# A change to a kernel

A Trainium2 kernel in raw Bass. Each change is traced through the code before it is run; then its result is given, and at the end why.

## The inputs

The reference program's inputs, by name, type and shape:

~~~text
x: float32 [16, 128, 256]
ctx_1024: float32 [16, 128, 256]
mask_Bx1xS2_ik1: int32 [16, 1, 128]
L0_ffn_in_proj_w: float32 [4, 768, 256]
L0_ffn_in_proj_b: float32 [4, 768]
L0_ffn_out_proj_w: float32 [4, 256, 256]
L0_ffn_out_proj_b: float32 [4, 256]
L0_ffn_ln1_w: float32 [4, 256]
L0_ffn_ln1_b: float32 [4, 256]
L0_ffn_lin1_w: float32 [4, 1024, 256]
L0_ffn_lin1_b: float32 [4, 1024]
L0_ffn_lin2_w: float32 [4, 256, 1024]
L0_ffn_lin2_b: float32 [4, 256]
L0_ffn_ln2_w: float32 [4, 256]
L0_ffn_ln2_b: float32 [4, 256]
L0_ffn_gate_w: float32 [4, 256]
L0_ffn_gate_b: float32 [4]
L1_xattn_Wq: float32 [256, 256]
L1_xattn_bq: float32 [256]
L1_xattn_Wk: float32 [256, 256]
L1_xattn_bk: float32 [256]
L1_xattn_Wv: float32 [256, 256]
L1_xattn_bv: float32 [256]
L1_xattn_Wo: float32 [256, 256]
L1_xattn_bo: float32 [256]
L1_ffn_index_b: int32 [512]
L1_ffn_index_t: int32 [512]
L1_ffn_sw1: float32 [128, 256]
L1_ffn_sb1: float32 [128]
L1_ffn_sw2: float32 [128, 256]
L1_ffn_sb2: float32 [128]
L1_ffn_sw3: float32 [256, 128]
L1_ffn_sb3: float32 [256]
L1_ffn_s_ln_g: float32 [128]
L1_ffn_s_ln_b: float32 [128]
L1_ffn_sg_w: float32 [1, 256]
L1_ffn_sg_b: float32 [1]
L1_ffn_eg_w: float32 [8, 256]
L1_ffn_eg_b: float32 [8]
L1_ffn_exp_bias: float32 [8]
L1_ffn_ew1: float32 [8, 128, 256]
L1_ffn_eb1: float32 [8, 128]
L1_ffn_ew2: float32 [8, 128, 256]
L1_ffn_eb2: float32 [8, 128]
L1_ffn_ew3: float32 [8, 256, 128]
L1_ffn_eb3: float32 [8, 256]
L1_ffn_sel_ln_g: float32 [128]
L1_ffn_sel_ln_b: float32 [128]
~~~

## The kernel

This version passes the check below. Parts that the changes do not touch are left out, as marked.

~~~python
import concourse.bass as bass
from concourse import mybir
from contextlib import ExitStack
B, S, D = 16, 128, 256
KC = D // 128
H, HD = 16, 16
E, TOPK = 4, 2
DFF = 1024
FC = DFF // 128
EM, HM, M = 8, 128, 512
MT = M // 128
UNITS = B * TOPK
# ... lines 13 to 21 left out
W_CAUS = KC * 4 * D
T_E12, T_E3 = 0, KC * EM * 2 * HM
T_ALL = T_E3 + EM * D
TCHUNKS = 12
TCH = T_ALL // TCHUNKS
V_QKV, V_OUT, V_L2, V_G1, V_B1, V_G2, V_B2 = 0, 768, 1024, 1280, 1536, 1792, 2048
V_EXP = 2304
V_ALL = E * V_EXP
VC_V, VC_O, VC_SG, VC_SB, VC_ALL = 0, 256, 512, 640, 768
U_EG, U_EB, U_GB, U_XB = 0, 128, 256, 265
U_ALL = U_XB + EM
R_STAGE, R_TVEC, R_COMB = 512, 512 + 2 * TCH, V_EXP + 512
R_FIN = R_COMB + MT * 3 * D
LOOP_B, LOOP_B_END = 4, 28
LOOP_C, LOOP_C_END = 4, 12
C_ID, C_ME, C_MO, C_RNK4, C_ID4, C_RNK8, C_M, C_HALF, C_EPS = 0, 128, 129, 130, 134, 138, 146, 150, 151
C_ALL = 152
# ... lines 39 to 49 left out
def norm_of(u):
    k = prep_of(u)
    return None if k is None else (k, k % B)
stats_of = norm_of
def attends(n):
    return not isinstance(n, int) or n >= 0
def causal(n):
    return isinstance(n, int) and n >= UNITS
# ... lines 58 to 61 left out
def encoder_kernel(nc, x_d, ctx_d, mask_d, w_d, wc_d, vec_d, vc_d, b1_d, gw_d, gb_d, sw_d, sv_d, tw_d, tvec_d, tg_d, tb_d,
# ... lines 63 to 66 left out
    AX = mybir.AxisListType
    ds = bass.ds
    stack = ExitStack()
    with stack:
        def sb(name, shape, dt=f32):
            return stack.enter_context(nc.sbuf_tensor(name, shape, dt))
        ps = stack.enter_context(nc.psum_tensor("ps", [128, 8, 512], f32))
# ... lines 74 to 76 left out
        vec = sb("vec", [128, V_ALL])
        b1hl = sb("b1hl", [128, B_ALL], bf16)
        cst = sb("cst", [128, C_ALL])
# ... lines 80 to 86 left out
        chosen = sb("chosen", [128, UNITS], i32)
# ... lines 88 to 99 left out
        pT = sb("pT", [128, H, 128])
# ... lines 101 to 116 left out
        t2 = sb("t2", [128, D])
        y2 = sb("y2", [128, D])
        st = sb("st", [128, 4, 6])
        mv = sb("mv", [128, 4, 2])
        rs = sb("rs", [128, 4, 1])
        junk = sb("junk", [128, 3])
# ... lines 123 to 131 left out
        vc = stage[:, :, :].rearrange("p a w -> p (a w)")[:, W_CAUS:W_CAUS + VC_ALL]
        tstage = vec[:, R_STAGE:R_STAGE + 2 * TCH].rearrange("p (a w) -> p a w", a=2)
        tvec = vec[:, R_TVEC:R_TVEC + U_ALL]
        acc, fin = x1b, x1
# ... lines 136 to 145 left out
        row_i, row_f, pos = rows[:, 0:2, :].bitcast(i32), rows[:, 2:4, :], rows[:, 4, :]
        row_tmp, row_flat, row_key = rows[:, 5, :], rows[:, 6, :], rows[:, 7, :]
        finD = vec[:, R_FIN:R_FIN + MT * D]
        idx_i = sb("idx_i", [128, 2, MT], i32)
        def sem(name):
            return stack.enter_context(nc.semaphore(name))
# ... lines 152 to 181 left out
        c_ctx, sw_in, sw_hi, sw_ready, sv_in, tw_in0, tw_in1, tw_hi, tw_lo, s_comb, s_shared, s_out = (
            sem("c_" + n) for n in ("ctx", "sw_in", "sw_hi", "sw_ready", "sv_in", "tw_in0", "tw_in1", "tw_hi", "tw_lo",
# ... lines 184 to 188 left out
        tg_in, tb_in, idx_in, row_in, tg_hi, tg_split, d_gidx, d_sidx, d_idx, d_gather, d_gshared, d_chain, d_fin, d_out = (
            sem("d_" + n) for n in ("tg_in", "tb_in", "idx_in", "row_in", "tg_hi", "tg_split", "gidx", "sidx", "idx", "gather", "gshared",
                                    "chain", "fin", "out"))
        d_xT, d_xhi, d_xsplit, d_gl, d_gb, d_ge, d_sel, d_diff, d_we, d_oT, d_oTs = (
            x1T_psum, x1T_hi, x1T_split, h_a, h_b, hh_a, hh_b, hl_a, hl_b, ff_psum, res2)
        d_bc, d_ohb, d_xm, d_h, d_e, d_var, d_veps, d_rstd, d_gn, d_gg, d_z, d_zT, d_zhi, d_zsplit, d_zm, d_o = (
            l1_stats, l1_var, l1_veps, l1_rstd, l1_xn, l2_var, l2_veps, l2_rstd, l2_xn, l2_g, l1_g, x1_ready, x1b_ready,
            l2_stats, y2_ready, x_acc)
        A1, D1 = B + 1, UNITS + 1
        tg = sb("tg", [128, KC, EM + 1])
        tg_h = sb("tg_h", [128, KC, EM + 1], bf16)
        tg_l = sb("tg_l", [128, KC, EM + 1], bf16)
        tb = v[0:EM, :, :].rearrange("p h k -> p (h k)")
        ids = sb("ids", [128, 10, MT])
        gidx = sb("gidx", [128, MT], i32)
        sidx = sb("sidx", [128, MT], i32)
# ... lines 205 to 211 stand in the diff
        free += MT * EM * 128
        xm = w_hi[:, free:free + 2 * EM * 2 * KC * 128].rearrange("p (a e c k) -> p a e c k", a=2, e=EM, k=128)
        free += 2 * EM * 2 * KC * 128
        zm = w_hi[:, free:free + 2 * EM * 2 * 128].rearrange("p (a e c k) -> p a e c k", a=2, e=EM, k=128)
        xT = w_lo[:, T_ALL:T_ALL + MT * 2 * KC * 128].rearrange("p (t c k) -> p t c k", t=MT, k=128)
        zT = w_lo[:, T_ALL + 2048:T_ALL + 2560].rearrange("p (a c k) -> p a c k", a=2, k=128)
# ... lines 218 to 232 left out
        block = stack.enter_context(nc.Block())
        @block.sync
        def _(sp):
            sp.dma_start(x[:, 0:2 * D], x_d[:, 0:2 * D]).then_inc(x_in0, 16)
            sp.dma_start(cst[:, :], cst_d).then_inc(cst_in, 16)
# ... lines 238 to 240 left out
            sp.dma_start(mask_i, mask_d.broadcast_to([128, B * S])).then_inc(mask_in, 16)
# ... lines 242 to 247 left out
            sp.dma_start(idx_i[:, 0, :], ib_d).then_inc(idx_in, 16)
            sp.dma_start(idx_i[:, 1, :], it_d).then_inc(idx_in, 16)
            sp.dma_start(gw[:, :, :], gw_d).then_inc(gw_in, 16)
            sp.dma_start(gate_b[:, :], gb_d.broadcast_to([128, E])).then_inc(gw_in, 16)
            for c0, width, rows_f in b1f:
                sp.dma_start(rows_f, b1_d[:, c0:c0 + width]).then_inc(b1_in, 16)
            sp.dma_start(s12_raw, sw_d[:, 0:KC * 2 * HM]).then_inc(sw_in, 16)
            sp.dma_start(s3_raw, sw_d[:, KC * 2 * HM:]).then_inc(sw_in, 16)
            sp.dma_start(s12_bias, sv_d[:, 0:D].broadcast_to([128, D])).then_inc(sv_in, 16)
            sp.dma_start(s3_bias, sv_d[:, D:2 * D].broadcast_to([128, D])).then_inc(sv_in, 16)
            sp.wait_ge(cst_ready, 1)
            def bias_rows(e):
                sp.dma_start(vec[:, ds(e * V_EXP + 2 * D, V_EXP - 2 * D)],
                             vec_d[:, ds(e * V_EXP + 2 * D, V_EXP - 2 * D)].broadcast_to([128, V_EXP - 2 * D])).then_inc(vec_in, 16)
# ... lines 262 to 280 left out
            sp.dma_start(vc, vc_d.broadcast_to([128, VC_ALL])).then_inc(vc_in, 16)
            sp.wait_ge(a_x, B)
            sp.dma_start(ctxc[:, :], ctx_d[:, 0:D]).then_inc(c_ctx, 16)
            def next_weights(c, j):
                sp.wait_ge(tw_lo, c - 1)
# ... lines 286 to 289 left out
            def put_tokens(b):
                sp.wait_ge(s_y, b + A1)
                sp.dma_start(comb_d[ds(b * S, S), 0:D], x[:, ds(b * D, D)]).then_inc(s_comb, 16)
                sp.dma_start(comb_d[ds(b * S, S), D:2 * D], t1[:, :]).then_inc(s_comb, 16)
            def put_shared(b):
                sp.wait_ge(s_sum, b + A1)
                sp.dma_start(shared_d[ds(b * S, S), :], acc[:, :]).then_inc(s_shared, 16)
                sp.dma_start(out[ds(b * S, S), :], fin[:, :]).then_inc(s_out, 16)
# ... lines 298 to 303 left out
            sp.wait_ge(y2_ready, UNITS)
            sp.dma_start(tstage[:, 0, :], tw_d[:, 0:TCH]).then_inc(tw_in0, 16)
            sp.dma_start(tstage[:, 1, :], tw_d[:, TCH:2 * TCH]).then_inc(tw_in1, 16)
            sp.dma_start(tvec, tvec_d.broadcast_to([128, U_ALL])).then_inc(tvec_in, 16)
# ... lines 308 to 310 left out
            sp.dma_start(row_i[:, 0, :], ibr_d.broadcast_to([128, M])).then_inc(row_in, 16)
            sp.dma_start(row_i[:, 1, :], itr_d.broadcast_to([128, M])).then_inc(row_in, 16)
            sp.dma_start(pos, pos_d.broadcast_to([128, M])).then_inc(row_in, 16)
            with sp.Fori(LOOP_C // 2, LOOP_C_END // 2) as i:
                for j in range(2):
                    put_tokens(i * 2 + (j - 1) if j else (i - 1) * 2 + 1)
                    put_shared((i - 2) * 2 + j)
                    next_context(i * 2 + (j + 3))
                    next_weights((i - 1) * 2 + j, j)
            for b in range(LOOP_C_END, B + 4):
                if served(b - 1):
                    put_tokens(b - 1)
                put_shared(b - 4)
                if served(b + 3):
                    next_context(b + 3)
                if b - 2 < TCHUNKS:
                    next_weights(b - 2, b % 2)
            sp.wait_ge(oT_psum, UNITS + B)
            sp.dma_start(tb, tb_d).then_inc(tb_in, 16)
            sp.wait_ge(s_comb, 16 * 2 * B)
            sp.wait_ge(s_shared, 16 * (B + 1))
            sp.wait_ge(s_out, 16 * (B + 1))
            sp.wait_ge(d_out, 16 * MT)
        @block.tensor
        def _(pe):
            mm = nc.tensor.matmul
            def transposed(src, bank, c0, n):
                for j in range(n):
# ... lines 339 to 524 left out
            def sh_z(b):
                pe.wait_ge(s_z, b + A1)
                transposed(lambda c: h[:, 512:512 + HM], 6, 256, 1).then_inc(s_zT, 1)
            def sh_out(b, follows):
                pe.wait_ge(s_zsplit, b + A1)
                pe.wait_ge(s_hb, follows + A1)
                split_products(ps[:, 7, 0:D], lambda c: hh[:, 0, :], lambda c: hl[:, 0, :],
                               lambda c: s3_hi, lambda c: s3_lo, 1).then_inc(s_o, 1)
# ... lines 533 to 535 left out
            def block(n, slot, ex, km, kp, fetch=None):
# ... lines 537 to 570 left out
            def block_c(b, slot, ex=None):
# ... lines 572 to 629 left out
            engines = [mybir.EngineType.PE]
# ... lines 631 to 636 left out
            with pe.Fori(LOOP_B // 2, LOOP_B_END // 2) as i:
                held = carried()
                def fetch():
                    _, new = nc.values_load_multi_w_load_instructions(
# ... lines 641 to 651 left out
            for n in range(LOOP_B_END, UNITS + 1):
                if n == UNITS - 1:
                    pe.wait_ge(wc_ready, 1)
                block(n, n % 2, lambda j: late(n + j), batch_of(n + 1), prep_of(n + 2))
            for b in range(1, LOOP_C):
                block_c(b, b % 2, late(UNITS - 1)[0] if b == 1 else None)
# ... lines 658 to 690 stand in the diff
            def chosen_products(dst, bias, t, masked, chunks, w0, stride):
                mm(dst, ohT[:, 128 * t:128 * t + 128], bias, start=True, stop=False)
                for e in range(EM):
                    for c in range(chunks):
                        w = slice(w0 + c * stride + D * e, w0 + c * stride + D * e + D)
                        mm(dst, masked[:, e, c, :], w_hi[:, w], start=False, stop=False)
# ... lines 697 to 699 left out
            def chosen_hidden(t):
                pe.wait_ge(d_xm, D1 + t)
                chosen_products(ps[:, t % 2, 0:2 * HM], tb[:, 0:2 * HM], t, xm[:, t % 2], KC, T_E12,
                                EM * 2 * HM).then_inc(d_h, 1)
            def chosen_z(t):
                pe.wait_ge(d_z, D1 + t)
# ... lines 706 to 717 stand in the diff
        @block.scalar
        def _(act):
            A = nc.scalar.activation
            def copy(dst, src):
                return nc.scalar.copy(dst, src)
            act.wait_ge(cst_in, 16)
            copy(identb[:, :], ident)
            def pair(i):
                n = [i * 2 + (j + 1) for j in range(2)]
                for j in range(2):
                    act.wait_ge(a_T, n[j])
                    copy(yca_hi[j][:, 0:4, :], ps[:, 4 * j, :].rearrange("p (c k) -> p c k", k=128)).then_inc(a_hi, 1)
                act.wait_ge(w_in0, i * 16 + 16)
                copy(w_hi[:, ds(i * (2 * WCH), WCH)], stage[:, 0, :]).then_inc(w_hi_ready, 1)
# ... lines 732 to 735 left out
                for j in range(2):
                    act.wait_ge(a_pT, n[j])
                    copy(h[:, 512 + 128 * j:640 + 128 * j], ps[:, 4 * j + 2, 0:128]).then_inc(a_pTs, 1)
                act.wait_ge(w_in1, i * 16 + 16)
                copy(w_hi[:, ds(i * (2 * WCH) + WCH, WCH)], stage[:, 1, :]).then_inc(w_hi_ready, 1)
            pair(0)
            act.wait_ge(kst_in, 16)
            copy(kst[:, :], kraw).then_inc(cst_ready, 1)
# ... lines 744 to 752 left out
            copy(wc_hi, wc_raw).then_inc(wc_hi_ready, 1)
            act.wait_ge(sw_in, 32)
            copy(s12_hi, s12_raw).then_inc(sw_hi, 1)
            copy(s3_hi, s3_raw).then_inc(sw_hi, 1)
            act.wait_ge(g_dve, 2)
            A(gl[:, 2, :], gl[:, 1, :], ACT.Exp).then_inc(g_exp, 1)
            def prep(k, n):
                act.wait_ge(yT_psum, k + 1)
                copy(ycT_hi[:, 0:n, :], ps[:, 4, 0:128 * n].rearrange("p (c k) -> p c k", k=128)).then_inc(yT_hi, 1)
# ... lines 762 to 789 left out
            def block(n, kp):
                m, f = n + 1, n - 1
                if attends(n):
                    exps(n)
                qk_hi(m)
                if attends(n):
                    o_evict(n)
                if encodes(f):
                    x1_hi(f)
                if attends(n):
                    oo(n)
                if encodes(f):
                    relu(f, 1)
                shift(m)
                if kp is not None:
                    prep(kp, 2 * KC if isinstance(kp, int) and kp >= B else KC)
                if encodes(f):
                    relu(f, 0)
            def tw(c, turn, j):
                act.wait_ge(tw_in1 if j else tw_in0, turn * 16)
                copy(w_hi[:, ds(c * TCH, TCH)], tstage[:, j, :]).then_inc(tw_hi, 1)
            def sh_y(b):
                act.wait_ge(s_yT, b + A1)
                copy(xh[:, :, :], ps[:, 6, 0:D].rearrange("p (c k) -> p c k", k=128)).then_inc(s_yhi, 1)
            def sh_e(b):
# ... lines 815 to 817 left out
                A(sde[:, 0:HM], h[:, 0:HM], ACT.Exp, scale=-1.0).then_inc(s_e, 1)
            def sh_zhi(b):
                act.wait_ge(s_zT, b + A1)
                copy(hh[:, 0, :], ps[:, 6, 256:256 + HM]).then_inc(s_zhi, 1)
            def block_c(b, weights=None):
                n, m = b + UNITS, b + (UNITS + 1)
                if served(b):
                    exps(n)
                if served(b + 1):
                    qk_hi(m)
                if served(b):
                    o_evict(n)
                if served(b - 1):
                    sh_y(b - 1)
                if weights is not None:
                    tw(*weights)
                if served(b):
                    oo(n)
                if served(b + 1):
                    shift(m)
                if served(b - 3):
                    sh_zhi(b - 3)
                if served(b + 2):
                    prep(b + (B + 2), 2 * KC)
                if served(b - 1):
                    sh_e(b - 1)
# ... lines 844 to 846 left out
            with act.Fori(LOOP_B // 2, LOOP_B_END // 2) as i:
                block(i * 2, i + 1)
                block(i * 2 + 1, None)
            for n in range(LOOP_B_END, UNITS + 1):
                block(n, prep_of(n + 2))
            for b in range(1, LOOP_C):
                block_c(b)
# ... lines 854 to 860 stand in the diff
            copy(tg_h[:, :, :], tg[:, :, :]).then_inc(tg_hi, 1)
            for i in range(2):
                act.wait_ge(d_xT, D1 + i)
                copy(xT[:, 2 * i:2 * i + 2, 0:KC, :],
# ... lines 865 to 878 stand in the diff
                A(de[:, HM * (t % 2):HM * (t % 2) + HM], ps[:, t % 2, 0:HM], ACT.Exp, scale=-1.0).then_inc(d_e, 1)
            def z_hi(t):
                act.wait_ge(d_zT, D1 + t)
                copy(zT[:, t % 2, 0, :], ps[:, 4 + t % 2, 0:HM]).then_inc(d_zhi, 1)
            for step, t in ((choice, 0), (choice, 1), (choice, 2), (hidden_exp, 0), (choice, 3), (hidden_exp, 1),
# ... lines 884 to 886 left out
        def _(dve):
            tt, ts, stt, cp = (nc.vector.tensor_tensor, nc.vector.tensor_scalar, nc.vector.scalar_tensor_tensor,
                               nc.vector.tensor_copy)
            def stats(src, i, n, done_stats, done_var):
                nc.vector.memset(junk[:, 0:1], 0.0)
                nc.vector.bn_stats(st[:, i, :], src).then_inc(done_stats, 1)
                dve.wait_ge(done_stats, n + 1)
                nc.vector.memset(junk[:, 1:2], 0.0)
                nc.vector.bn_aggr(mv[:, i, :], st[:, i, :]).then_inc(done_var, 1)
            def normalized(dst, src, i):
                return ts(dst, src, mv[:, i, 0:1], rs[:, i, :], ALU.subtract, ALU.mult)
            nc.vector.memset(ones[:, :], 1.0).then_inc(ones_ready, 1)
            nc.vector.memset(junk[:, 0:1], 0.0).then_inc(s_shared, 16)
            nc.vector.memset(junk[:, 1:2], 0.0).then_inc(s_out, 16)
            dve.wait_ge(s_shared, 16)
# ... lines 902 to 908 left out
            def pair_tokens(i):
                for j in range(2):
                    dve.wait_ge(a_rstd, i * 2 + (j + 1))
                    normalized(ya[j][:, :], tokens_of(i)[j], j).then_inc(a_q, 1)
                for j in range(2):
                    m01, neg = h[:, 256 * j:256 * j + S], h[:, 256 * j + S:256 * j + 2 * S]
                    mi = mask_i[:, ds(i * (2 * S) + j * S, S)]
                    ts(m01, mi, 0.0, None, ALU.not_equal).then_inc(a_m01, 1)
                    dve.wait_ge(a_m01, i * 2 + (j + 1))
                    ts(neg, m01, 1.0, -NEG / SCALE_A, ALU.subtract, ALU.mult).then_inc(a_neg, 1)
            def gate_tokens(i):
                for j in range(2):
                    dve.wait_ge(a_grstd, i * 2 + (j + 1))
                    normalized(tg2[j][:, :], tokens_of(i)[j], 2 + j).then_inc(a_g, 1)
            def gate_means(i):
                for j in range(2):
                    dve.wait_ge(a_gm, i * 2 + (j + 1))
                    ts(gmean[:, :, ds(i * 2 + j, 1)], ps[:, 4 * j + 3, 0:KC].rearrange("p (c o) -> p c o", o=1), 1.0 / S,
                       None, ALU.mult).then_inc(a_gmean, 1)
# ... lines 928 to 1040 left out
            def y_stats_of(xb, k):
                stats(xb, 0, k, y_stats, y_var)
            def y_of(xb, k, used):
                dve.wait_ge(y_rstd, k + 1)
                if used is not None:
                    dve.wait_ge(yT_psum, k)
                    dve.wait_ge(ybo_ready, used)
                normalized(y[:, :], xb, 0).then_inc(y_ready, 1)
            def y_low(k, n):
                dve.wait_ge(yT_hi, k + 1)
                tt(ycT_lo[:, 0:n, :], ps[:, 4, 0:128 * n].rearrange("p (c k) -> p c k", k=128), ycT_hi[:, 0:n, :],
                   ALU.subtract).then_inc(yT_ready, 1)
# ... lines 1053 to 1122 left out
            def bias_of(u):
                return vec[:, ds(dve.value_load(chosen[0:1, ds(u, 1)], min_val=0, max_val=E - 1) * V_EXP + (V_QKV + 2 * D), D)]
            def at(b):
                return x[:, ds(b * D, D)]
# ... lines 1127 to 1130 left out
            def block(n, slot, bias_m, add_b, ks, kp):
# ... lines 1132 to 1170 left out
            def stats_c(b):
                dve.wait_ge(res1, b + (UNITS + 1))
                stats(at(b), 1, b + B, s_stats, s_var)
            def sh_y(b):
# ... lines 1175 to 1178 left out
                normalized(t1[:, :], at(b), 1).then_inc(s_y, 1)
# ... lines 1180 to 1183 left out
            def sh_bias(b):
                dve.wait_ge(s_h, b + A1)
                tt(h[:, 0:2 * HM], ps[:, 7, 256:256 + 2 * HM], s12_bias, ALU.add).then_inc(s_hb, 1)
            def sh_silu(b):
                dve.wait_ge(s_e, b + A1)
                ts(sde[:, HM:2 * HM], sde[:, 0:HM], 1.0, None, ALU.add).then_inc(s_e1, 1)
                dve.wait_ge(s_e1, b + A1)
                nc.vector.reciprocal(sde[:, 0:HM], sde[:, HM:2 * HM]).then_inc(s_r, 1)
                dve.wait_ge(s_r, b + A1)
                tt(h[:, 2 * HM:3 * HM], h[:, 0:HM], sde[:, 0:HM], ALU.mult).then_inc(s_a, 1)
            def sh_gate(b):
                dve.wait_ge(s_a, b + A1)
                if not isinstance(b, int) or b > 0:
                    dve.wait_ge(s_gn, b + (A1 - 1))
                tt(h[:, 3 * HM:4 * HM], h[:, 2 * HM:3 * HM], h[:, HM:2 * HM], ALU.mult).then_inc(s_g, 1)
            def sh_gstats(b):
                dve.wait_ge(s_g, b + A1)
                stats(h[:, 3 * HM:4 * HM], 3, b + B, s_gst, s_gvar)
            def sh_gnorm(b):
                dve.wait_ge(s_grs, b + A1)
                if not isinstance(b, int) or b > 0:
                    dve.wait_ge(s_gg, b + (A1 - 1))
                normalized(h[:, 640:640 + HM], h[:, 3 * HM:4 * HM], 3).then_inc(s_gn, 1)
            def sh_zlow(b):
                dve.wait_ge(s_zhi, b + A1)
                tt(hl[:, 0, :], ps[:, 6, 256:256 + HM], hh[:, 0, :], ALU.subtract).then_inc(s_zsplit, 1)
            def sh_sum(b):
# ... lines 1211 to 1217 stand in the diff
                    h_low(rest - 2, 1)
                    h_low(rest - 2, 0)
                if served(b - 1):
                    stats_c(b - 1)
                if served(b + 3):
                    y_stats_of(at(b + 3), b + (B + 3))
                if served(b - 2):
# ... lines 1225 to 1230 stand in the diff
                    norm2(rest - 3)
                if served(b - 3):
                    sh_gnorm(b - 3)
                if served(b + 1):
                    bias_v(m, 1 - slot, vc[:, VC_V:VC_V + D])
                    qk_low(m)
# ... lines 1237 to 1255 left out
                if served(b - 3):
                    sh_zlow(b - 3)
                if served(b):
                    x3(n, b, slot)
                if served(b - 1):
                    sh_bias(b - 1)
                if served(b + 2):
# ... lines 1263 to 1292 stand in the diff
                ins.then_inc(d_idx, 1)
                dve.wait_ge(d_idx, links[0])
            def rows_of(src_b, src_t, fb, ft, tmp, flat, key):
                for src, f, size in ((src_b, fb, B), (src_t, ft, S)):
                    i_link(cp(f, src))
                    i_link(ts(tmp, f, 0.0, float(size), ALU.is_lt, ALU.mult))
                    i_link(tt(f, f, tmp, ALU.add))
                i_link(ts(tmp, fb, 0.0, None, ALU.is_lt))
                i_link(ts(flat, fb, float(B - 1), None, ALU.is_gt))
                i_link(tt(tmp, tmp, flat, ALU.add))
                i_link(ts(flat, ft, 0.0, None, ALU.is_lt))
                i_link(tt(tmp, tmp, flat, ALU.add))
                i_link(ts(flat, ft, float(S - 1), None, ALU.is_gt))
                i_link(tt(tmp, tmp, flat, ALU.add))
                i_link(ts(key, tmp, float(4 * B * S), None, ALU.mult))
                i_link(ts(fb, fb, 0.0, float(B - 1), ALU.max, ALU.min))
                i_link(ts(ft, ft, 0.0, float(S - 1), ALU.max, ALU.min))
# ... lines 1310 to 1321 stand in the diff
            for i in range(2):
# ... lines 1323 to 1328 stand in the diff
                ins.then_inc(d_chain, 1)
                dve.wait_ge(d_chain, step[0])
            def per_token(k):
                return dsm[:, k, :].rearrange("p (t o) -> p t o", o=1).broadcast_to([128, MT, EM])
            def const_t(c0, n, src):
# ... lines 1334 to 1340 stand in the diff
            link(tt(dg[:, 4, :, 0:EM], dg[:, 3, :, 1:EM + 1], const_t(U_XB, EM, tvec), ALU.add))
            link(nc.vector.tensor_reduce(dsm[:, 0, :], dg[:, 4, :, 0:EM], AX.X, ALU.max))
            link(tt(dg[:, 5, :, 0:EM], dg[:, 4, :, 0:EM], per_token(0), ALU.is_equal))
            link(tt(dg[:, 6, :, 0:EM], dg[:, 5, :, 0:EM], const_t(C_RNK8, EM, cst), ALU.mult))
# ... lines 1345 to 1353 stand in the diff
            link(ts(dsm[:, 5, :], dsm[:, 4, :], -1.0, 1.0, ALU.mult, ALU.add))
            def mask_tokens(t):
                dve.wait_ge(d_ohb, D1 + t)
                if t >= 2:
                    dve.wait_ge(d_h, D1 + t - 2)
                oh = ohb[:, t, :, :].rearrange("p e (o k) -> p e o k", o=1)
                tt(xm[:, t % 2], xT[:, t, :, :].rearrange("p (o c) k -> p o c k", o=1).broadcast_to([128, EM, 2 * KC, 128]),
                   oh.broadcast_to([128, EM, 2 * KC, 128]), ALU.mult).then_inc(d_xm, 1)
# ... lines 1362 to 1376 stand in the diff
                dve.wait_ge(d_zsplit, D1 + t)
                oh = ohb[:, t, :, :].rearrange("p e (o k) -> p e o k", o=1)
# ... lines 1379 to 1385 stand in the diff
                         comb[:, t * 3 * D:t * 3 * D + D], ALU.mult, ALU.add))
# ... lines 1387 to 1412 stand in the diff
            def rstd(i, n, var, veps, done):
                pool.wait_ge(var, n)
                tt(rs[:, i, :], mv[:, i, 1:2], cst[:, C_EPS:C_EPS + 1], ALU.add).then_inc(veps, 1)
                pool.wait_ge(veps, n)
                tt(rs[:, i, :], rs[:, i, :], halves, ALU.pow).then_inc(done, 1)
# ... lines 1418 to 1446 left out
            def at(b):
                return x[:, ds(b * D, D)]
            def y_root(k):
                rstd(0, k + 1, y_var, y_veps, y_rstd)
            def y_bias(u, k, slot, base):
# ... lines 1452 to 1454 left out
                tt(ybo[:, slot, :], y[:, :], vec[:, ds(base + V_OUT, D)], ALU.add).then_inc(ybo_ready, 1)
            def x_bias(b, slot):
                pool.wait_ge(res1, b + (UNITS - 1))
                pool.wait_ge(x_acc, b * 2 + 2)
                tt(ybo[:, slot, :], at(b), vc[:, VC_O:VC_O + D], ALU.add).then_inc(ybo_ready, 1)
            def affine1(u, base):
                pool.wait_ge(l1_xn, u + 1)
                tt(x1[:, :], x1[:, :], vec[:, ds(base + V_G1, D)], ALU.mult).then_inc(l1_g, 1)
                pool.wait_ge(l1_g, u + 1)
                tt(x1[:, :], x1[:, :], vec[:, ds(base + V_B1, D)], ALU.add).then_inc(x1_ready, 1)
# ... lines 1465 to 1474 left out
            def block(n, slot, ex, kp, km):
                m, f = n + 1, n - 1
                if encodes(n - 3):
                    rstd(2, n - 2, l2_var, l2_veps, l2_rstd)
                if encodes(f):
                    rstd(1, n, l1_var, l1_veps, l1_rstd)
                if kp is not None:
                    y_root(kp)
                if encodes(f):
                    affine1(f, ex(-1))
                    x1_bias(f, 1 - slot, ex(-1))
                if encodes(n - 3):
                    affine2(n - 3, ex(-3))
                if causal(m):
                    x_bias(m - UNITS, 1 - slot)
                else:
                    y_bias(m, km, 1 - slot, ex(1))
# ... lines 1492 to 1501 left out
            def sh_sum(b):
                pool.wait_ge(s_sh, b + A1)
                pool.wait_ge(s_out, b * 16 + 16)
                tt(fin[:, :], acc[:, :], at(b), ALU.add).then_inc(s_sum, 1)
            def block_c(b, slot, ex=None, weights=None, between=None):
                n = b + UNITS
                if served(b - 1):
                    rstd(1, b + (A1 - 1), s_var, s_veps, s_rstd)
                if between is not None:
                    between()
                if ex is not None:
                    rstd(2, n - 2, l2_var, l2_veps, l2_rstd)
                    affine2(n - 3, ex)
                if served(b - 3):
                    rstd(3, b + (A1 - 3), s_gvar, s_gveps, s_grs)
                    sh_affine(b - 3)
                if served(b + 3):
                    y_root(b + (B + 3))
                if served(b + 1):
                    x_bias(b + 1, 1 - slot)
                if served(b - 4):
                    sh_sum(b - 4)
                if weights is not None:
                    tw(*weights)
            pool.wait_ge(g_ready, 1)
            pool.wait_ge(vc_in, 16)
# ... lines 1528 to 1535 left out
            engines = [mybir.EngineType.Pool]
# ... lines 1537 to 1541 left out
            with pool.Fori(LOOP_B // 2, LOOP_B_END // 2) as i:
                held = carried()
                _, new = nc.values_load_multi_w_load_instructions(
# ... lines 1545 to 1563 left out
            def gather(c0, c1, rows_d, done):
                for t in range(MT):
                    nc.gpsimd.indirect_dma_start(out=comb[:, t * 3 * D + c0:t * 3 * D + c1], out_offset=None,
                                                 in_=rows_d[:, :],
                                                 in_offset=bass.IndirectOffsetOnAxis(ap=gidx[:, t:t + 1], axis=0)
                                                 ).then_inc(done, 16)
            def gather_tokens():
                pool.wait_ge(s_comb, 16 * 2 * B)
                pool.wait_ge(d_gidx, 1)
                gather(0, 2 * D, comb_d, d_gather)
# ... lines 1574 to 1589 stand in the diff
            pool.wait_ge(s_out, 16 * (B + 1))
            for t in range(MT):
                pool.wait_ge(d_fin, t + 1)
                nc.gpsimd.indirect_dma_start(out=out[:, :],
                                             out_offset=bass.IndirectOffsetOnAxis(ap=sidx[:, t:t + 1], axis=0),
                                             in_=finD[:, t * D:(t + 1) * D], in_offset=None,
                                             bounds_check=B * S - 1, oob_is_err=False).then_inc(d_out, 16)
# ... lines 1597 to 1615 left out
    return c, k, np.arange(M, dtype=np.float32)[None, :]
# ... lines 1617 to 1619 left out
def kernel(**inputs):
# ... lines 1621 to 1625 left out
    at = {k[9:]: v for k, v in a.items() if k.startswith("L1_xattn_")}
# ... lines 1627 to 1632 left out
    vec = cat([cat([f0["in_proj_b"][e], f0["out_proj_b"][e], f0["lin2_b"][e], f0["ln1_w"][e], f0["ln1_b"][e],
                    f0["ln2_w"][e], f0["ln2_b"][e]]) for e in range(E)])[None, :]
    vc = cat([at["bv"], at["bo"], f1["s_ln_g"], f1["s_ln_b"]])[None, :]
# ... lines 1636 to 1642 left out
    tvec = cat([f1["sel_ln_g"], f1["sel_ln_b"],
                f1["sg_b"], f1["eg_b"], f1["exp_bias"]])[None, :]
    tg = cat([f1["sg_w"], f1["eg_w"]]).T.reshape(KC, 128, EM + 1).transpose(1, 0, 2)
    tb = cat([f1["eb1"], f1["eb2"], f1["eb3"]], axis=1)
    cst, kst, pos = _consts(np)
# ... lines 1648 to 1660 left out
    shared = nc.dram_tensor("shared", (B * S, D), mybir.dt.float32, kind="Internal").ap()
# ... lines 1662 to 1664 left out
~~~

## The check

Each version is built for the chip and then run in the instruction-level simulator with its race detector on. The run must end, and the outputs must be finite and agree with the reference within bounds. A version can fail by a data race, a semaphore race, a deadlock, NaN or inf, wrong values, a read of memory that it has not written, or a refusal by the build. The simulator fills memory that was never written with NaN and refuses most reads of bytes that still belong to an earlier tile.

## Change 1, to the kernel above

~~~diff
--- before.py
+++ after.py
@@ -205,7 +205,8 @@
         dg = stage[:, 0, 0:9 * MT * (EM + 1)].rearrange("p (k t e) -> p k t e", k=9, t=MT)
         dsm = sb("dsm", [128, 8, MT])
         de = y2
-        ohT = h[0:EM, 512:512 + M]
+        flat_pT = pT[:, :, :].rearrange("p h q -> p (h q)")
+        hD, sum_odd, ohT = flat_pT[:, 0:4 * HM], flat_pT[:, 512:512 + D], flat_pT[0:EM, 1024:1024 + M]
         ohTb = o[0:EM, :].bitcast(bf16)
         free = T_ALL
         ohb = w_hi[:, free:free + MT * EM * 128].rearrange("p (t e k) -> p t e k", t=MT, k=128)
@@ -658,33 +659,37 @@
             with pe.Fori(LOOP_C // 2, LOOP_C_END // 2) as i:
                 block_c(i * 2, 0)
                 block_c(i * 2 + 1, 1)
-            for b in range(LOOP_C_END, B + 4):
+            for b in range(LOOP_C_END, B + 1):
                 block_c(b, b % 2)
-            pe.wait_ge(tw_lo, TCHUNKS)
-            pe.wait_ge(tw_hi, TCHUNKS)
             pe.wait_ge(d_gather, 16 * MT)
             for t in range(MT):
                 last = transposed(lambda c: comb[:, t * 3 * D + D + 128 * c:t * 3 * D + D + 128 * c + 128], 4 + t // 2,
                                   256 * (t % 2), KC)
                 if t % 2:
                     last.then_inc(d_xT, 1)
+            sh_out(B - 3, B - 1)
             pe.wait_ge(tg_split, 1)
             for t in range(MT):
                 pe.wait_ge(d_xsplit, D1 + t // 2)
                 last = split_products(ps[:, 3, 16 * t:16 * t + EM + 1], lambda c: xT[:, t, c, :],
                                       lambda c: xT[:, t, KC + c, :], lambda c: tg_h[:, c, :], lambda c: tg_l[:, c, :], KC)
             last.then_inc(d_gl, 1)
+            sh_z(B - 2)
             pe.wait_ge(d_sel, D1)
             for t in range(MT):
                 last = nc.tensor.transpose(ps[0:EM, 4, 128 * t:128 * t + 128], dg[:, 7, t, 0:EM], ident)
             last.then_inc(d_oT, 1)
+            sh_out(B - 2, B - 1)
+            sh_z(B - 1)
             pe.wait_ge(d_oTs, D1 + 1)
             pe.wait_ge(tb_in, 16)
+            pe.wait_ge(tw_lo, TCHUNKS)
+            pe.wait_ge(tw_hi, TCHUNKS)
             def choice(t):
                 if t > 0:
                     pe.wait_ge(d_ohb, D1 + t - 1)
                 for e in range(EM):
-                    last = mm(ps[:, 6 + e // 4, 128 * (e % 4):128 * (e % 4) + 128],
+                    last = mm(ps[:, 2 + e // 4, 128 * (e % 4):128 * (e % 4) + 128],
                               identb[0:EM, e:e + 1].broadcast_to([EM, 128]), ohTb[:, 128 * t:128 * t + 128],
                               start=True, stop=True)
                 last.then_inc(d_bc, 1)
@@ -706,12 +711,18 @@
                 transposed(lambda c: y[:, 128 * (t % 2):128 * (t % 2) + 128], 4 + t % 2, 0, 1).then_inc(d_zT, 1)
             def chosen_out(t):
                 pe.wait_ge(d_zm, D1 + t)
+                if t == 0:
+                    pe.wait_ge(d_ohb, D1 + MT - 1)
                 if t >= 2:
                     pe.wait_ge(d_fin, t - 1)
                 chosen_products(ps[:, 2 + t % 2, 0:D], tb[:, 2 * HM:2 * HM + D], t, zm[:, t % 2], 1, T_E3,
                                 0).then_inc(d_o, 1)
             assert MT == 4
-            for step, t in ((choice, 0), (choice, 1), (chosen_hidden, 0), (choice, 2), (chosen_hidden, 1), (choice, 3),
+            choice(0)
+            choice(1)
+            chosen_hidden(0)
+            sh_out(B - 1, B - 1)
+            for step, t in ((choice, 2), (chosen_hidden, 1), (choice, 3),
                             (chosen_z, 0), (chosen_hidden, 2), (chosen_out, 0), (chosen_z, 1), (chosen_hidden, 3),
                             (chosen_out, 1), (chosen_z, 2), (chosen_out, 2), (chosen_z, 3), (chosen_out, 3)):
                 step(t)
@@ -854,7 +865,7 @@
             with act.Fori(LOOP_C // 2, LOOP_C_END // 2) as i:
                 for j in range(2):
                     block_c(i * 2 + j, ((i - LOOP_C // 2) * 2 + j, i - (LOOP_C // 2 - 1), j))
-            for b in range(LOOP_C_END, B + 4):
+            for b in range(LOOP_C_END, B + 1):
                 c = b - LOOP_C
                 block_c(b, (c, c // 2 + 1, c % 2) if c < TCHUNKS else None)
             act.wait_ge(tg_in, 16)
@@ -865,14 +876,16 @@
                      ps[:, 4 + i, :].rearrange("p (t c k) -> p t c k", t=2, k=128)).then_inc(d_xhi, 1)
             act.wait_ge(d_gb, D1)
             A(dg[:, 1, :, :], dg[:, 0, :, :], ACT.Exp, scale=-1.0).then_inc(d_ge, 1)
+            sh_zhi(B - 2)
             act.wait_ge(d_oT, D1)
             copy(ohTb, ps[0:EM, 4, :]).then_inc(d_oTs, 1)
             copy(ohT, ps[0:EM, 4, :]).then_inc(d_oTs, 1)
             act.wait_ge(d_diff, D1)
             A(dsm[:, 4, :], dsm[:, 3, :], ACT.Exp, scale=-1.0).then_inc(d_we, 1)
+            sh_zhi(B - 1)
             def choice(t):
                 act.wait_ge(d_bc, D1 + t)
-                copy(ohb[:, t, :, :], ps[:, 6:8, :].rearrange("p a (e k) -> p (a e) k", k=128)).then_inc(d_ohb, 1)
+                copy(ohb[:, t, :, :], ps[:, 2:4, :].rearrange("p a (e k) -> p (a e) k", k=128)).then_inc(d_ohb, 1)
             def hidden_exp(t):
                 act.wait_ge(d_h, D1 + t)
                 copy(qk[:, 256 * (t % 2):256 * (t % 2) + 256], ps[:, t % 2, 0:2 * HM])
@@ -1211,7 +1224,7 @@
                 dve.wait_ge(s_o, b + A1)
                 dve.wait_ge(s_shared, b * 16 + 16)
                 tt(acc[:, :], ps[:, 7, 0:D], s3_bias, ALU.add).then_inc(s_sh, 1)
-            def block_c(b, slot):
+            def block_c(b, slot, between=None):
                 n, m = b + UNITS, b + (UNITS + 1)
                 rest = n if isinstance(n, int) else 2 * UNITS
                 if rest - 2 < UNITS:
@@ -1225,6 +1238,8 @@
                     sh_silu(b - 2)
                 if served(b - 1):
                     sh_y(b - 1)
+                if between is not None:
+                    between()
                 if rest - 4 < UNITS:
                     add_expert(rest - 4, at((rest - 4) // 2))
                 if rest - 3 < UNITS:
@@ -1263,30 +1278,6 @@
                     y_low(b + (B + 2), 2 * KC)
                 if served(b + 3):
                     y_of(at(b + 3), b + (B + 3), UNITS)
-            y_stats_of(at(0), 0)
-            y_of(at(0), 0, None)
-            y_low(0, KC)
-            for n in range(-1, LOOP_B):
-                block(n, n % 2, bias_of(n + 1), (n - 4) // 2, stats_of(n + 3), norm_of(n + 2))
-            with dve.Fori(LOOP_B // 2, LOOP_B_END // 2) as i:
-                _, e = nc.values_load_multi_w_load_instructions(
-                    chosen[0:1, ds(i * 2 + 1, 2)], engines=[mybir.EngineType.DVE], min_val=0, max_val=E - 1)
-                bias = [vec[:, ds(j * V_EXP + (V_QKV + 2 * D), D)] for j in e]
-                block(i * 2, 0, bias[0], i - 2, None, (i + 1, i + 1))
-                block(i * 2 + 1, 1, bias[1], i - 2, (i + 2, i + 2), None)
-            dve.wait_ge(vc_in, 16)
-            for n in range(LOOP_B_END, UNITS + 1):
-                block(n, n % 2, vc[:, VC_V:VC_V + D] if causal(n + 1) else bias_of(n + 1), (n - 4) // 2, stats_of(n + 3),
-                      norm_of(n + 2))
-            y_of(at(3), B + 3, UNITS)
-            dve.wait_ge(sv_in, 32)
-            for b in range(1, LOOP_C):
-                block_c(b, b % 2)
-            with dve.Fori(LOOP_C // 2, LOOP_C_END // 2) as i:
-                block_c(i * 2, 0)
-                block_c(i * 2 + 1, 1)
-            for b in range(LOOP_C_END, B - 1):
-                block_c(b, b % 2)
             links = [0]
             def i_link(ins):
                 links[0] += 1
@@ -1310,12 +1301,51 @@
                 i_link(ts(fb, fb, float(S), None, ALU.mult))
                 i_link(tt(flat, fb, ft, ALU.add))
                 i_link(tt(key, key, flat, ALU.add))
-            dve.wait_ge(idx_in, 32)
-            rows_of(idx_i[:, 0, :], idx_i[:, 1, :], ids[:, 0, :], ids[:, 1, :], ids[:, 2, :], ids[:, 3, :], ids[:, 4, :])
-            i_link(cp(gidx[:, :], ids[:, 3, :]))
-            nc.vector.memset(junk[:, 2:3], 0.0).then_inc(d_gidx, 1)
-            for b in range(B - 1, B + 4):
+            def token_rows():
+                dve.wait_ge(idx_in, 32)
+                rows_of(idx_i[:, 0, :], idx_i[:, 1, :], ids[:, 0, :], ids[:, 1, :], ids[:, 2, :], ids[:, 3, :], ids[:, 4, :])
+                i_link(cp(gidx[:, :], ids[:, 3, :]))
+                nc.vector.memset(junk[:, 2:3], 0.0).then_inc(d_gidx, 1)
+            def keys_as_rows():
+                dve.wait_ge(row_in, 16 * 3)
+                rows_of(row_i[:, 0, :], row_i[:, 1, :], row_f[:, 0, :], row_f[:, 1, :], row_tmp, row_flat,
+                        row_key)
+            def last_of_equal(t):
+                i_link(stt(row_tmp, row_key, ids[:, 4, t:t + 1], pos, ALU.is_equal, ALU.mult))
+                i_link(nc.vector.tensor_reduce(ids[:, 5, t:t + 1], row_tmp, AX.X, ALU.max))
+            def stored_rows():
+                i_link(tt(ids[:, 6, :], ids[:, 5, :], cst[:, C_M:C_M + MT], ALU.is_gt))
+                i_link(ts(ids[:, 7, :], ids[:, 6, :], float(4 * B * S), None, ALU.mult))
+                i_link(tt(ids[:, 8, :], ids[:, 7, :], ids[:, 4, :], ALU.add))
+                i_link(cp(sidx[:, :], ids[:, 8, :]))
+                nc.vector.memset(junk[:, 0:1], 0.0).then_inc(d_sidx, 1)
+            y_stats_of(at(0), 0)
+            y_of(at(0), 0, None)
+            y_low(0, KC)
+            for n in range(-1, LOOP_B):
+                block(n, n % 2, bias_of(n + 1), (n - 4) // 2, stats_of(n + 3), norm_of(n + 2))
+                if n == 0:
+                    token_rows()
+            with dve.Fori(LOOP_B // 2, LOOP_B_END // 2) as i:
+                _, e = nc.values_load_multi_w_load_instructions(
+                    chosen[0:1, ds(i * 2 + 1, 2)], engines=[mybir.EngineType.DVE], min_val=0, max_val=E - 1)
+                bias = [vec[:, ds(j * V_EXP + (V_QKV + 2 * D), D)] for j in e]
+                block(i * 2, 0, bias[0], i - 2, None, (i + 1, i + 1))
+                block(i * 2 + 1, 1, bias[1], i - 2, (i + 2, i + 2), None)
+            dve.wait_ge(vc_in, 16)
+            for n in range(LOOP_B_END, UNITS + 1):
+                block(n, n % 2, vc[:, VC_V:VC_V + D] if causal(n + 1) else bias_of(n + 1), (n - 4) // 2, stats_of(n + 3),
+                      norm_of(n + 2))
+            y_of(at(3), B + 3, UNITS)
+            dve.wait_ge(sv_in, 32)
+            for b in range(1, LOOP_C):
                 block_c(b, b % 2)
+            with dve.Fori(LOOP_C // 2, LOOP_C_END // 2) as i:
+                block_c(i * 2, 0)
+                block_c(i * 2 + 1, 1)
+            for b in range(LOOP_C_END, B):
+                block_c(b, b % 2)
+            block_c(B, 0, keys_as_rows)
             dve.wait_ge(tvec_in, 16)
             dve.wait_ge(tg_hi, 1)
             tt(tg_l[:, :, :], tg[:, :, :], tg_h[:, :, :], ALU.subtract).then_inc(tg_split, 1)
@@ -1323,6 +1353,9 @@
                 dve.wait_ge(d_xhi, D1 + i)
                 tt(xT[:, 2 * i:2 * i + 2, KC:2 * KC, :], ps[:, 4 + i, :].rearrange("p (t c k) -> p t c k", t=2, k=128),
                    xT[:, 2 * i:2 * i + 2, 0:KC, :], ALU.subtract).then_inc(d_xsplit, 1)
+            sh_silu(B - 1)
+            sh_gnorm(B - 2)
+            sh_sum(B - 3)
             step = [0]
             def link(ins):
                 step[0] += 1
@@ -1334,7 +1367,9 @@
                 return src[:, c0:c0 + n].rearrange("p (o e) -> p o e", o=1).broadcast_to([128, MT, n])
             dve.wait_ge(d_gl, D1)
             tt(dg[:, 0, :, :], ps[:, 3, 0:16 * MT].rearrange("p (t k) -> p t k", k=16)[:, :, 0:EM + 1],
-               const_t(U_GB, EM + 1, tvec), ALU.add).then_inc(d_gb, 1)
+                   const_t(U_GB, EM + 1, tvec), ALU.add).then_inc(d_gb, 1)
+            sh_gate(B - 1)
+            sh_gstats(B - 1)
             dve.wait_ge(d_ge, D1)
             link(ts(dg[:, 2, :, :], dg[:, 1, :, :], 1.0, None, ALU.add))
             link(nc.vector.reciprocal(dg[:, 3, :, :], dg[:, 2, :, :]))
@@ -1345,9 +1380,11 @@
             link(nc.vector.tensor_reduce(dsm[:, 1, :], dg[:, 6, :, 0:EM], AX.X, ALU.max))
             tt(dg[:, 7, :, 0:EM], dg[:, 6, :, 0:EM], per_token(1), ALU.is_equal).then_inc(d_sel, 1)
             dve.wait_ge(d_sel, D1)
+            sh_zlow(B - 2)
             link(tt(dg[:, 8, :, 0:EM], dg[:, 7, :, 0:EM], dg[:, 3, :, 1:EM + 1], ALU.mult))
             link(nc.vector.tensor_reduce(dsm[:, 2, :], dg[:, 8, :, 0:EM], AX.X, ALU.add))
             tt(dsm[:, 3, :], dg[:, 3, :, 0], dsm[:, 2, :], ALU.subtract).then_inc(d_diff, 1)
+            sh_gnorm(B - 1)
             dve.wait_ge(d_we, D1)
             link(ts(dsm[:, 5, :], dsm[:, 4, :], 1.0, None, ALU.add))
             link(nc.vector.reciprocal(dsm[:, 4, :], dsm[:, 5, :]))
@@ -1362,15 +1399,15 @@
             def gated(t):
                 h12 = qk[:, 256 * (t % 2):256 * (t % 2) + 256]
                 dve.wait_ge(d_e, D1 + t)
-                link(ts(h[:, 0:HM], de[:, HM * (t % 2):HM * (t % 2) + HM], 1.0, None, ALU.add))
-                link(nc.vector.reciprocal(h[:, HM:2 * HM], h[:, 0:HM]))
-                link(tt(h[:, 0:HM], h12[:, 0:HM], h[:, HM:2 * HM], ALU.mult))
-                link(tt(h[:, 2 * HM:3 * HM], h[:, 0:HM], h12[:, HM:2 * HM], ALU.mult))
-                link(nc.vector.bn_stats(st[:, 2, :], h[:, 2 * HM:3 * HM]))
+                link(ts(hD[:, 0:HM], de[:, HM * (t % 2):HM * (t % 2) + HM], 1.0, None, ALU.add))
+                link(nc.vector.reciprocal(hD[:, HM:2 * HM], hD[:, 0:HM]))
+                link(tt(hD[:, 0:HM], h12[:, 0:HM], hD[:, HM:2 * HM], ALU.mult))
+                link(tt(hD[:, 2 * HM:3 * HM], hD[:, 0:HM], h12[:, HM:2 * HM], ALU.mult))
+                link(nc.vector.bn_stats(st[:, 2, :], hD[:, 2 * HM:3 * HM]))
                 nc.vector.bn_aggr(mv[:, 2, :], st[:, 2, :]).then_inc(d_var, 1)
             def gated_norm(t):
                 dve.wait_ge(d_rstd, D1 + t)
-                normalized(h[:, 3 * HM:4 * HM], h[:, 2 * HM:3 * HM], 2).then_inc(d_gn, 1)
+                normalized(hD[:, 3 * HM:4 * HM], hD[:, 2 * HM:3 * HM], 2).then_inc(d_gn, 1)
             def mask_z(t):
                 dve.wait_ge(d_zhi, D1 + t)
                 tt(zT[:, t % 2, 1, :], ps[:, 4 + t % 2, 0:HM], zT[:, t % 2, 0, :], ALU.subtract).then_inc(d_zsplit, 1)
@@ -1379,7 +1416,7 @@
                 tt(zm[:, t % 2], zT[:, t % 2, :, :].rearrange("p (o c) k -> p o c k", o=1).broadcast_to([128, EM, 2, 128]),
                    oh.broadcast_to([128, EM, 2, 128]), ALU.mult).then_inc(d_zm, 1)
             def final(t):
-                shared = (t2, acc)[t % 2]
+                shared = (t2, sum_odd)[t % 2]
                 if t == 0:
                     dve.wait_ge(d_gshared, 16 * MT)
                 link(stt(shared[:, :], comb[:, t * 3 * D + 2 * D:(t + 1) * 3 * D], dsm[:, 4, t:t + 1],
@@ -1387,26 +1424,19 @@
                 dve.wait_ge(d_o, D1 + t)
                 stt(finD[:, t * D:(t + 1) * D], ps[:, 2 + t % 2, 0:D], dsm[:, 5, t:t + 1], shared[:, :],
                     ALU.mult, ALU.add).then_inc(d_fin, 1)
-            def keys_as_rows(t):
-                dve.wait_ge(row_in, 16 * 3)
-                rows_of(row_i[:, 0, :], row_i[:, 1, :], row_f[:, 0, :], row_f[:, 1, :], row_tmp, row_flat,
-                        row_key)
-            def last_of_equal(t):
-                i_link(stt(row_tmp, row_key, ids[:, 4, t:t + 1], pos, ALU.is_equal, ALU.mult))
-                i_link(nc.vector.tensor_reduce(ids[:, 5, t:t + 1], row_tmp, AX.X, ALU.max))
-            def stored_rows(t):
-                i_link(tt(ids[:, 6, :], ids[:, 5, :], cst[:, C_M:C_M + MT], ALU.is_gt))
-                i_link(ts(ids[:, 7, :], ids[:, 6, :], float(4 * B * S), None, ALU.mult))
-                i_link(tt(ids[:, 8, :], ids[:, 7, :], ids[:, 4, :], ALU.add))
-                i_link(cp(sidx[:, :], ids[:, 8, :]))
-                nc.vector.memset(junk[:, 0:1], 0.0).then_inc(d_sidx, 1)
-            for step_of, t in ((mask_tokens, 0), (mask_tokens, 1), (keys_as_rows, None), (gated, 0),
-                               (mask_tokens, 2), (gated_norm, 0), (mask_z, 0), (gated, 1), (mask_tokens, 3),
+            sh_sum(B - 2)
+            mask_tokens(0)
+            sh_zlow(B - 1)
+            mask_tokens(1)
+            sh_sum(B - 1)
+            for step_of, t in ((gated, 0), (mask_tokens, 2), (gated_norm, 0), (mask_z, 0), (gated, 1), (mask_tokens, 3),
                                (gated_norm, 1), (last_of_equal, 0), (mask_z, 1), (gated, 2), (gated_norm, 2),
                                (last_of_equal, 1), (final, 0), (mask_z, 2), (gated, 3), (gated_norm, 3),
-                               (last_of_equal, 2), (final, 1), (mask_z, 3), (last_of_equal, 3), (stored_rows, None),
-                               (final, 2), (final, 3)):
+                               (last_of_equal, 2), (final, 1), (mask_z, 3), (last_of_equal, 3)):
                 step_of(t)
+            stored_rows()
+            final(2)
+            final(3)
         @block.gpsimd
         def _(pool):
             tt = nc.gpsimd.tensor_tensor
@@ -1574,16 +1604,17 @@
             for b in range(LOOP_C_END, B + 4):
                 c = b - LOOP_C
                 block_c(b, b % 2, None, (c, c % 2) if c < TCHUNKS else None, gather_tokens if b == B else None)
-            pool.wait_ge(s_shared, 16 * (B + 1))
-            gather(2 * D, 3 * D, shared_d, d_gshared)
             pool.wait_ge(tvec_in, 16)
             for t in range(MT):
+                if t == 1:
+                    pool.wait_ge(s_shared, 16 * (B + 1))
+                    gather(2 * D, 3 * D, shared_d, d_gshared)
                 rstd(2, t + D1, d_var, d_veps, d_rstd)
                 pool.wait_ge(d_gn, t + D1)
                 if t >= 2:
                     pool.wait_ge(d_zT, t + D1 - 2)
                 z = y[:, 128 * (t % 2):128 * (t % 2) + 128]
-                tt(z, h[:, 3 * HM:4 * HM], tvec[:, U_EG:U_EG + HM], ALU.mult).then_inc(d_gg, 1)
+                tt(z, hD[:, 3 * HM:4 * HM], tvec[:, U_EG:U_EG + HM], ALU.mult).then_inc(d_gg, 1)
                 pool.wait_ge(d_gg, t + D1)
                 tt(z, z, tvec[:, U_EB:U_EB + HM], ALU.add).then_inc(d_z, 1)
             pool.wait_ge(d_sidx, 1)
~~~

### Trace

1. The diff, hunk by hunk.
 - Setup: `ohT` leaves `h` for `flat_pT[0:EM, 1024:1536]`. `hD` is `flat_pT[:, 0:512]` and `sum_odd` is `flat_pT[:, 512:768]`.
 - PE: peeled `block_c` stops after b = B = 16. `sh_out(13)`, `sh_z(14)`, `sh_out(14)`, `sh_z(15)` and `sh_out(15)` are placed inside the final stage. The `tw_lo`/`tw_hi` waits move later. `choice` uses banks 2 and 3 instead of 6 and 7, and `chosen_out(0)` waits on `d_ohb`.
 - ACT: `block_c` stops after 16, `sh_zhi(14)` and `sh_zhi(15)` are interleaved, and `choice` reads banks 2:4.
 - DVE: `block_c` gains `between`. `token_rows` runs after block n = 0, and `keys_as_rows` runs inside `block_c(16)`. The tails `sh_silu(15)`, `sh_gate(15)`, `sh_gstats(15)`, `sh_gnorm(14/15)`, `sh_zlow(14/15)` and `sh_sum(13/14/15)` are interleaved. `hD` replaces `h`, and `sum_odd` replaces `acc`.
 - Pool: its loop still runs to b = 19. The shared gather moves to t == 1, and `z` reads `hD`.
 - SP: no hunk.

2. Are the removed trips fully replaced? ACT at b = 16 has done `sh_y(15)`, `sh_e(15)` and `sh_zhi(13)`; zhi 14 and 15 are left and both are added. DVE at b = 16 has done silu 14, gnorm 13, zlow 13 and bias 15. The diff adds silu 15, gnorm 14 and 15, zlow 14 and 15, and sum 13, 14 and 15. Pool keeps affine 14 and 15 and sums 13 to 15 in trips 17 to 19. The stage counts match. The PE body of `block_c` is left out, but the added calls fit the same stagger.

3. `choice` on banks 2 and 3: does it overwrite the gate logits in bank 3? DVE reads them in the op that raises `d_gb`. That leads through `d_ge`, the link chain, `d_sel`, `d_oT` and `d_oTs`, and PE waits for `d_oTs` at `D1 + 1` before `choice(0)`. Later, `chosen_out(0)` writes bank 2 and waits `d_ohb >= D1 + 3`, which is ACT's fourth read. That closes the bank reuse.

4. Bank 7, columns 0:256: can `sh_out(14)` overwrite before `sh_sum(13)` has read? PE waits `d_sel` first, and DVE issues `d_sel` after `sh_sum(13)`. `sh_out(15)` follows `chosen_hidden(0)`, which waits `d_xm >= D1`, raised by `mask_tokens(0)` after `sh_sum(14)`. The Trainium skill, in "TensorE: Matmul & The Clock Gate", has matmuls complete in program order and ACT/DVE queues as strict FIFO. These semaphore waits cover the bank.

5. `hh`/`hl` and bank 6: `sh_z(14)` comes after `sh_out(13)`, which waited `s_zsplit` for 13. `sh_z(15)` comes after `sh_out(14)`, which waited for 14. The old halves are used before they are rewritten.

6. `flat_pT`: is attention still reading `pT`? `d_gather` needs `s_comb >= 512`, whose last share comes from `put_tokens(15)` after `sh_y(15)`, which follows `res1` of the last attention. `ohT` is written after `d_oT`, later still. `hD` and `sum_odd` are first written after that, and each is written before it is read.

7. `token_rows` at n = 0: `idx_in` reaches 32 from two early SP DMAs. `ids` and `gidx` are their own tensors, so there is no reuse. `keys_as_rows` in `block_c(16)` waits `row_in >= 48`, and those DMAs precede SP's C loop. The allocation of `rows` is left out, so its overlap cannot be judged.

8. Does the middle of the interleaving make progress?
 - `sh_sum(13)` needs `s_o` of 13, which PE issues before waiting `tg_split`.
 - `sh_gnorm(14)` needs Pool's `rstd(3)` in trip 17, which needs `s_gvar` of 14 from `block_c(16)`.
 - ACT's `sh_zhi(14)` needs `sh_z(14)`, which PE issues after `d_gl` and which needs Pool's affine 14.
 - `sh_gnorm(15)` needs Pool trip 18's `rstd`. It stands behind Pool `sh_sum(13)`, whose `s_out` term comes from `put_shared(12)`.
 
 All of these are reachable. After them PE issues `sh_out(14)` and `sh_z(15)`, and ACT does `sh_zhi(15)`.

9. Next, PE runs `pe.wait_ge(d_oTs, D1 + 1)` and then `pe.wait_ge(tb_in, 16)`. Who raises `tb_in`? The printed line is SP's `sp.dma_start(tb, tb_d).then_inc(tb_in, 16)`. It stands after SP's whole `for b in range(LOOP_C_END, B + 4)` and after `sp.wait_ge(oT_psum, UNITS + B)`.

10. SP's last trips by number:
 - b = 16: `put_tokens(15)`, `put_shared(12)`.
 - b = 17: `put_shared(13)`.
 - b = 18: `put_shared(14)`.
 - b = 19: `put_shared(15)`, which starts with `sp.wait_ge(s_sum, 15 + 17)`, that is 32.
 
 The `tb` DMA is behind that wait in SP's own stream.

11. Who brings `s_sum` to 32? Pool trip 19 calls `sh_sum(15)`, which waits `s_sh >= 32`. That increment is DVE's `sh_sum(15)`, which waits `s_o >= 32`. That is PE's `sh_out(15, 15)`. In the new code it stands after `choice(0)`, `choice(1)` and `chosen_hidden(0)`, all of which stand after `pe.wait_ge(tb_in, 16)`.

12. Does another path break this? `s_sum` for 14 can arrive: `sh_out(14)` precedes the `tb_in` wait, DVE `sh_sum(14)` precedes `mask_tokens(0)`, and Pool trip 18 finishes. SP completes `put_shared(14)` and stops at 15. PE is stopped at `tb_in` = 0. ACT waits in `choice(0)` for `d_bc`. DVE waits in `mask_tokens(0)` for `d_ohb >= 33`, even before its `sh_sum(15)`. Pool waits for `s_sh`. So the loop closes twice, through `sh_out(15)` on PE and through `mask_tokens(0)` on DVE. In the old code PE ran trips 17 to 19, `sh_out(15)` among them, before its `tb_in` wait, so `tb` arrived.

13. Remaining places: Pool's shared gather at t == 1 waits `s_shared >= 272`, behind the same `put_shared(15)`. DVE's `final(0)` needs `d_gshared`, and by then `gated(0)` and `gated_norm(0)` have supplied Pool's t = 0, so that move adds no cycle of its own. The late `tw` waits are satisfied by trip 15.

14. Weighing: the bank moves and buffer moves close. The cycle SP `put_shared(15)` → Pool `sh_sum(15)` → DVE `sh_sum(15)` → PE `sh_out(15)` → `tb_in` → SP rests on printed lines and holds on every schedule. The unseen `rows` overlap is only a possibility. The forecast is a deadlock near the start of the final stage.

Verdict before the run: it deadlocks (chance of passing: 3 in 100).

### Result

The version deadlocked.

~~~text
DeadlockException: Deadlock detected!
simulate(): machine quiescent with 20 timeline(s) still parked — deadlock:
  core 0 I-11059: parked on SemWait { wait: SyncWait { sync_type: semaphore, id: 197, ant_name: Some("l1_var"), wait_mode: sem_ge_imm, wait_value: Some(33), wait_reg: None }, receive_overhead_ns: 7 }
  core 0 I-12408: parked on SemWait { wait: SyncWait { sync_type: semaphore, id: 155, ant_name: Some("a_gm"), wait_mode: sem_ge_imm, wait_value: Some(32), wait_reg: None }, receive_overhead_ns: 8 }
  core 0 I-367: parked on SemWait { wait: SyncWait { sync_type: semaphore, id: 156, ant_name: Some("a_gmean"), wait_mode: sem_ge_imm, wait_value: Some(32), wait_reg: None }, receive_overhead_ns: 0 }
  core 0 I-7980: parked on SemWait { wait: SyncWait { sync_type: semaphore, id: 236, ant_name: Some("d_tb_in"), wait_mode: sem_ge_imm, wait_value: Some(16), wait_reg: None }, receive_overhead_ns: 12 }
  core 0 I-8928: parked on SemWait { wait: SyncWait { sync_type: semaphore, id: 196, ant_name: Some("l1_stats"), wait_mode: sem_ge_imm, wait_value: Some(33), wait_reg: None }, receive_overhead_ns: 8 }
[cut]
~~~

## Trying a fix

Steps 9 to 12 found this fault. Instruction I-7980 parks on `d_tb_in` at 16, PE's wait before `choice(0)`; the cut message shows no SP line. The `tb` load must precede `put_shared(15)` in SP's stream, with its `oT_psum` guard kept.

~~~diff
--- before.py
+++ after.py
@@ -322,4 +322,7 @@
                 if served(b - 1):
                     put_tokens(b - 1)
+                if b == B:
+                    sp.wait_ge(oT_psum, UNITS + B)
+                    sp.dma_start(tb, tb_d).then_inc(tb_in, 16)
                 put_shared(b - 4)
                 if served(b + 3):
@@ -327,6 +330,4 @@
                 if b - 2 < TCHUNKS:
                     next_weights(b - 2, b % 2)
-            sp.wait_ge(oT_psum, UNITS + B)
-            sp.dma_start(tb, tb_d).then_inc(tb_in, 16)
             sp.wait_ge(s_comb, 16 * 2 * B)
             sp.wait_ge(s_shared, 16 * (B + 1))
~~~

SP now loads `tb` at b = 16, after `put_tokens(15)` and before `put_shared(12)`. Its wait for 48 counts of `oT_psum` does not depend on `tb` or on `put_shared(12)` and later, so PE can reach `sh_out(15)` and `put_shared(15)` can follow. The load still fires once. The risks are a left-out user of `v`, and a race that the deadlock hid, such as `rows` being used earlier by `keys_as_rows`. Neither shows in printed lines, so passing is likely. Chance of passing: 80 in 100.

The patched version passed the check.

The pass confirms that the early `tb` load ends the deadlock and shows no hidden second fault; the patched version was not run on a chip. The patch cures the fault: one load moves with its guard, and no part of the change is given up. The lines that raise `oT_psum` and the other uses of `v` are left out, so that this guard is enough at the earlier place rests on the pass in the simulator. "The cut message shows no SP line" is likely false: I-367 is likely SP's `s_sum` wait, an unprinted alias. "Must precede" is too strong: another queue could issue it.

## Why change 1 failed

The rule comes from the code: each queue passes its waits in order, so a load must not stand behind a wait that needs work gated by that load. In the kernel before, PE ran trips 17 to 19 before the `tb_in` wait, which protected the same SP order. A chip would hang too (not run), which the Trainium skill on debugging hangs calls an unsatisfiable set of waits.

The trace in hindsight. The forecast was right, and by the real cause. Steps 9 to 12 decided it, and the parked waits on `l1_var` 33 and `l1_stats` 33 match step 12's places for DVE and ACT, since `d_ohb` and `d_bc` are those semaphores. Step 2 leaned on left-out PE lines for the stage offsets, and step 7 left the storage of `rows` open; the patched version keeps both arrangements, so its pass settles them for the simulator only. No second fault was named, and none showed.

To carry over. When work is moved behind a wait on one engine, find the instruction that raises that wait's semaphore and list every wait ahead of it on its own queue. Follow each back, and see whether one needs the moved work.
